# A change to a kernel

A Trainium2 kernel in raw Bass. Each change is traced through the code before it is run; then its result is given, and at the end why.

## The inputs

From the reference program:

~~~python
kernel_name = 'mk_decoder_preln_d1_seqx_r4_6ab490'
~~~

The reference program's inputs, by name, type and shape:

~~~text
x: float32 [8, 256, 512]
ctx_2048: float32 [8, 256, 512]
L0_attn_w_qkv: float32 [1536, 512]
L0_attn_w_out: float32 [512, 512]
L0_xattn_encoding: float32 [2, 1, 1, 512, 16]
L0_xattn_Wq: float32 [256, 256]
L0_xattn_bq: float32 [256]
L0_xattn_Wk: float32 [256, 256]
L0_xattn_bk: float32 [256]
L0_xattn_Wv: float32 [256, 256]
L0_xattn_bv: float32 [256]
L0_xattn_Wm: float32 [256, 256]
L0_xattn_bm: float32 [256]
L0_ffn_Wg: float32 [16, 512]
L0_ffn_W1: float32 [16, 352, 512]
L0_ffn_W3: float32 [16, 352, 512]
L0_ffn_W2: float32 [16, 512, 352]
L0_ffn_Ws1: float32 [704, 512]
L0_ffn_Ws3: float32 [704, 512]
L0_ffn_Ws2: float32 [512, 704]
~~~

## The kernel

This version passes the check below. Parts that the changes do not touch are left out, as marked.

~~~python
import numpy as np
import concourse.bass as bass
from concourse import mybir
from contextlib import ExitStack
P = 128
B, S, D = 8, 256, 512
T = B * S
NT = T // P
H = 16
G = 512
DC = D // P
HD = D // H
CH = S
CC = CH // P
XHD = CH // H
E, GR, EG = 16, 4, 4
# ... lines 17 to 19 left out
I = 352
IC = (I + P - 1) // P
IP = IC * P
I_ROWS = [min(P, I - c * P) for c in range(IC)]
EW = 2 * DC * I
WC = EW + IC * D
PIECES = [(c * 2 * I, 2 * I) for c in range(DC)] + [(EW + n * IC * D // 2, IC * D // 2) for n in range(2)]
NP = len(PIECES)
MAX_TILES = T * TOPK // P + E
TILES = 2 * ((MAX_TILES + 1) // 2) + 4
# ... lines 30 to 38 left out
QB, PB, PR = 96, 96, 97
F32 = mybir.dt.float32
F16 = mybir.dt.float16
# ... lines 42 to 47 left out
    def __init__(self, engine, sem, per_round=0, turn=0):
        self.engine, self.sem, self.n = engine, sem, 0
# ... lines 50 to 56 left out
def split_product(nc, out, lhs, rhs, chunks):
    last = None
    for c in range(chunks):
        for n, (a, b) in enumerate(PRODUCTS):
            last = nc.tensor.matmul(out, lhs(a, c), rhs(b, c), start=(c == 0 and n == 0),
                                    stop=(c == chunks - 1 and n == len(PRODUCTS) - 1))
    return last
def layer_norm(nc, name, x_sb, xn, ident, rows=None, source=None, before=lambda block: None, after=lambda block: None):
    with ExitStack() as ctx:
        sb = lambda n, s, d: ctx.enter_context(nc.sbuf_tensor(f"{name}_{n}", s, d))
        sem = lambda n: ctx.enter_context(nc.semaphore(f"{name}_{n}"))
# ... lines 68 to 73 left out
        turned = ctx.enter_context(nc.psum_tensor(f"{name}_turned", [P, 4, 2, DC, P], F16))
# ... lines 75 to 78 left out
        block = ctx.enter_context(nc.Block())
        @block.sync
        def _(sp):
            if source is not None:
                for q in range(4):
                    sp.dma_start(x_sb[:, 4 * q:4 * q + 4, :],
                                 source[4 * q:4 * q + 4].rearrange("t p d -> p t d")).then_inc(loaded[q], 16)
        before(block)
        @block.vector
        def _(dve):
# ... lines 89 to 105 left out
            def keep_rows(t):
                dve.wait_ge(low_ready, t + 1)
                nc.vector.tensor_copy(rows[:, t, :, :], pair[:, t % 4, :, :]).then_inc(row_kept, 1)
# ... lines 109 to 121 left out
        def _(act):
            act.wait_ge(moments_ready, 1)
            nc.scalar.activation(std[:, :], std[:, :], ACT.Sqrt).then_inc(std_ready, 1)
            def keep(t):
                act.wait_ge(turn_ready, t + 1)
                nc.scalar.activation(
                    xn[:, :, :, t * P:(t + 1) * P].rearrange("p h c n -> p (h c) n"),
                    turned[:, t % 4, :, :, :].rearrange("p h c n -> p (h c) n"), ACT.Copy).then_inc(stored, 1)
            for t in range(NT):
                act.wait_ge(norm_ready, t + 1)
                if t >= 4:
                    act.wait_ge(turn_ready, t - 3)
                    if rows is not None:
                        act.wait_ge(row_kept, t - 3)
                nc.scalar.activation(pair[:, t % 4, 0, :], norm[:, t % 4, :], ACT.Copy).then_inc(high_ready, 1)
                if t >= 2:
                    keep(t - 2)
            keep(NT - 2)
            keep(NT - 1)
        @block.tensor
        def _(pe):
            for t in range(NT):
                pe.wait_ge(low_ready, t + 1)
                if t >= 4:
                    pe.wait_ge(stored, t - 3)
                for h in range(2):
                    for c in range(DC):
                        last = nc.tensor.transpose(turned[:, t % 4, h, c, :],
                                                   pair[:, t % 4, h, c * P:(c + 1) * P], ident[:, :])
                last.then_inc(turn_ready, 1)
        after(block)
class WeightSplit:
    def __init__(self, nc, ctx):
        self.nc = nc
        self.loaded = [ctx.enter_context(nc.semaphore(f"split_loaded{n}")) for n in range(DC + 1)]
        self.high_ready = ctx.enter_context(nc.semaphore("split_high_ready"))
        self.low_ready = ctx.enter_context(nc.semaphore("split_low_ready"))
        self.loads, self.done = [0] * (DC + 1), 0
    def __call__(self, jobs, block=None):
# ... lines 161 to 167 left out
    def programs(self, block, jobs, arrived, done):
        nc, loaded, high_ready, low_ready = self.nc, self.loaded, self.high_ready, self.low_ready
        @block.sync
        def _(sp):
            for n, (dram, raw, _pair) in enumerate(jobs):
                sp.dma_start(raw, dram).then_inc(loaded[n], 16)
        @block.scalar
        def _(act):
            for n, (_dram, raw, pair) in enumerate(jobs):
                act.wait_ge(loaded[n], arrived[n])
                nc.scalar.activation(pair[0], raw, ACT.Copy).then_inc(high_ready, 1)
        @block.gpsimd
        def _(pool):
            for n, (_dram, raw, pair) in enumerate(jobs):
                pool.wait_ge(high_ready, done + n + 1)
                nc.gpsimd.tensor_tensor(pair[1], raw, pair[0], ALU.subtract).then_inc(low_ready, 1)
def self_attention(nc, split, x_sb, ident, x_dram, wqkv_dram, wout_dram, slot_rows, slot_outs, cleared):
    SCALE = float(HD) ** -0.5
    with ExitStack() as ctx:
        sb = lambda n, s, d: ctx.enter_context(nc.sbuf_tensor(f"sa_{n}", s, d))
        pb = lambda n, s, d: ctx.enter_context(nc.psum_tensor(f"sa_{n}", s, d))
        sem = lambda n: ctx.enter_context(nc.semaphore(f"sa_{n}"))
# ... lines 190 to 197 left out
        with ExitStack() as raws:
            raw = raws.enter_context(nc.sbuf_tensor("sa_raw", [P, DC, 3 * D], F32))
# ... lines 200 to 235 left out
            def _(pool):
                nc.gpsimd.memset(mask4[:, :, :], 0.0).then_inc(made, 1)
                nc.gpsimd.memset(mask2[:, :, :, :], 0.0).then_inc(made, 1)
                nc.gpsimd.memset(maskt[:, :, :], 0.0).then_inc(made, 1)
                nc.gpsimd.memset(identb[:, :], 0.0).then_inc(made, 1)
                nc.gpsimd.memset(ones[:, :], 1.0).then_inc(made_f, 1)
                nc.gpsimd.memset(zeros[:, :], 0.0).then_inc(made_f, 1)
                pool.wait_ge(made, 4)
                nc.gpsimd.affine_select(out=mask4[:, :, :], in_=mask4[:, :, :], compare_op=ALU.is_ge, fill=MASKED,
                                        base=0, pattern=[[0, 4], [-1, P]], channel_multiplier=1).then_inc(made_f, 1)
                nc.gpsimd.affine_select(out=mask2[:, :, 1, :], in_=mask2[:, :, 1, :], compare_op=ALU.is_ge, fill=MASKED,
                                        base=0, pattern=[[0, 2], [-1, P]], channel_multiplier=1).then_inc(made_f, 1)
                nc.gpsimd.affine_select(out=maskt[:, 0:3:2, :], in_=maskt[:, 0:3:2, :], compare_op=ALU.is_ge, fill=MASKED,
                                        base=0, pattern=[[0, 2], [1, P]], channel_multiplier=-1).then_inc(made_f, 1)
                nc.gpsimd.affine_select(out=identb[:, :], in_=identb[:, :], compare_op=ALU.not_equal, fill=1.0,
                                        base=0, pattern=[[-1, P]], channel_multiplier=1).then_inc(made_f, 1)
            @block.vector
            def _(dve):
                nc.vector.memset(ks[PB:PR, :, :], 1.0).then_inc(made_f, 1)
        block = ctx.enter_context(nc.Block())
        @block.tensor
        def _(pe):
            with pe.Fori(0, T // G) as g:
                def unit(u, lhs, rhs):
                    pe.wait_ge(proj_free, UNITS * g + u + 1)
                    split_product(nc, proj[:, u % 2, :], lhs, rhs, DC).then_inc(proj_done, 1)
# ... lines 262 to 268 left out
                for bb in range(2):
                    for hq in range(4):
                        for part in range(3):
# ... lines 272 to 279 left out
                            for k in range(heads):
                                h = 4 * hq + (2 * (part - 1) if part else 0) + k
                                last = nc.tensor.matmul(bank[:, k * keys:(k + 1) * keys],
# ... lines 283 to 285 left out
                            last.then_inc(score_done, 1)
# ... lines 287 to 290 left out
                for t in range(4):
                    last = nc.tensor.transpose(mtp[:, t * P:(t + 1) * P], nm[:, t, :], ident[:, :])
                last.then_inc(mt_done, 1)
                def transposed_scores(p):
# ... lines 295 to 297 left out
                    for i in range(2):
# ... lines 299 to 304 left out
                        last = nc.tensor.matmul(bank[:, S:S + P], ks[0:PR, h, k0 + P:k0 + S],
                                                qs[0:PR, h, k0 + P:k0 + S], start=False, stop=True,
                                                skip_group_check=True)
                    last.then_inc(st_done, 1)
                def values(qd):
# ... lines 310 to 315 left out
                    for out, values_of in zip(weighed(hq), (True, False)):
                        for kt in range(2):
                            for j in range(4):
# ... lines 319 to 322 left out
                                last = nc.tensor.matmul(out[j * HD:(j + 1) * HD, cols], lhs,
# ... lines 324 to 326 left out
                    last.then_inc(pv_done, 1)
# ... lines 328 to 339 left out
        def _(dve):
            dve.sem_inc(proj_free, 2)
            dve.sem_inc(norm_done, 1)
            with dve.Fori(0, T // G) as g:
                link = Chain(dve, dve_chain, DVE_LINKS, g)
                for u in range(2 * DC):
                    dve.wait_ge(high_ready, 2 * DC * g + u + 1)
                    nc.vector.tensor_tensor(qk[:, 1, u, :], proj[:, u % 2, :], qk[:, 0, u, :],
                                            ALU.subtract).then_inc(proj_free, 1)
                for t in range(4):
                    dve.wait_ge(proj_done, UNITS * g + 2 * DC + t + 1)
# ... lines 351 to 382 left out
        def _(act):
            with act.Fori(0, T // G) as g:
                for u in range(2 * DC):
                    act.wait_ge(proj_done, UNITS * g + u + 1)
                    nc.scalar.activation(qk[:, 0, u, :], proj[:, u % 2, :], ACT.Copy).then_inc(high_ready, 1)
                act.wait_ge(mt_done, g + 1)
                nc.scalar.activation(mt[:, :], pv[0:H, 0:G // 2].bitcast(F16), ACT.Copy).then_inc(mt_ready, 1)
                def high(hq):
                    act.wait_ge(norm_done, 4 * g + hq + 2)
                    nc.scalar.activation(yt[:, 0, hq, :], yf[:, hq % 2, :], ACT.Copy).then_inc(y_high, 1)
                for p in range(PAIRS):
                    act.wait_ge(st_done, PAIRS * g + p + 1)
                    if p >= 4:
                        act.wait_ge(pv_done, 8 * g + p // 2 - 1)
                    nc.scalar.activation(pt[:, p % 4, :, 0:3 * P], sc[:, 2 * (p % 2):2 * (p % 2) + 2, 0:3 * P],
                                         ACT.Exp, scale=SCALE).then_inc(exp_done, 1)
                    if p % 4 == 3 and p > 3:
                        high(p // 4 - 1)
                high(3)
        @block.gpsimd
        def _(pool):
            with pool.Fori(0, T // G) as g:
                for hq in range(4):
                    pool.wait_ge(y_high, 4 * g + hq + 1)
                    nc.gpsimd.tensor_tensor(yt[:, 1, hq, :], yf[:, hq % 2, :], yt[:, 0, hq, :],
                                            ALU.subtract).then_inc(y_low, 1)
            pool.wait_ge(cleared, 16 * (CLEARS + 1) * T // G)
        @block.sync
        def _(sp):
            with sp.Fori(0, T // G) as g:
                for side in range(2):
                    sp.wait_ge(proj_free, UNITS * g + 2 + DC * (side + 1))
                    for part in range(2):
                        sp.dma_start(scratch[part, side * D:(side + 1) * D].rearrange("(c p) n -> p c n", p=P),
                                     qk[:, part, side * DC:(side + 1) * DC, :]).then_inc(spilled, 16)
# ... lines 418 to 433 left out
def row_moments(nc, name, x_sb, mean, rstd, beside):
    with ExitStack() as ctx:
        sb = lambda n, s, d: ctx.enter_context(nc.sbuf_tensor(f"{name}_{n}", s, d))
        sem = lambda n: ctx.enter_context(nc.semaphore(f"{name}_{n}"))
# ... lines 438 to 441 left out
        block = ctx.enter_context(nc.Block())
        beside(block)
        @block.vector
        def _(dve):
            link = Chain(dve, dve_chain)
            for t in range(NT):
                link(nc.vector.bn_stats(stats[:, t, :], x_sb[:, t, :]))
            dve.wait_ge(dve_chain, NT)
            for t in range(NT):
                link(nc.vector.bn_aggr(moments[:, t, :], stats[:, t, :]))
            dve.wait_ge(dve_chain, 2 * NT)
            nc.vector.tensor_scalar(std[:, :], moments[:, :, 1], EPS, None, ALU.add).then_inc(moments_ready, 1)
            link(nc.vector.tensor_copy(mean[:, :], moments[:, :, 0]))
            dve.wait_ge(std_ready, 1)
            nc.vector.reciprocal(rstd[:, :], std[:, :])
        @block.scalar
        def _(act):
            act.wait_ge(moments_ready, 1)
            nc.scalar.activation(std[:, :], std[:, :], ACT.Sqrt).then_inc(std_ready, 1)
def cross_attention(nc, split, x_sb, ctx_dram, enc_dram, w_dram, b_dram, bv_dram, wm_dram, bm_dram, we_dram, we_pairs):
    SCALE = float(XHD) ** -0.5
    BANKS, QUADS = 4 * H, 16
    SR, TR, VR = 2, 3, 1
# ... lines 465 to 468 left out
    with ExitStack() as ctx:
        sb = lambda n, s, d: ctx.enter_context(nc.sbuf_tensor(f"ca_{n}", s, d))
        pb = lambda n, s, d: ctx.enter_context(nc.psum_tensor(f"ca_{n}", s, d))
        sem = lambda n: ctx.enter_context(nc.semaphore(f"ca_{n}"))
# ... lines 473 to 476 left out
        with ExitStack() as raws:
            raw = raws.enter_context(nc.sbuf_tensor("ca_raw", [P, 3, CC, CH], F32))
# ... lines 479 to 507 left out
        turned = sb("turned", [P, G // 32, 32], F32)
# ... lines 509 to 529 left out
        w_loaded, w_stored = [sem(f"w_loaded{k}") for k in range(3)], [sem(f"w_stored{k}") for k in range(2)]
# ... lines 531 to 534 left out
            def _(sp):
                for f in range(2):
                    for j in range(8):
                        sp.dma_start(freq[j * XHD:(j + 1) * XHD, f, :], enc_dram[f]).then_inc(loads, 16)
                sp.dma_start(bqk[:, :], b_dram).then_inc(loads, 16)
                sp.dma_start(bm[:, :], bm_dram).then_inc(loads, 16)
                sp.dma_start(bv[:, :, :].rearrange("p h d -> p (h d)"), bv_dram).then_inc(loads, 16)
                sp.wait_ge(loads, 16 * 19)
            @block.gpsimd
            def _(pool):
                nc.gpsimd.memset(identh[:, :], 0.0).then_inc(made, 1)
                nc.gpsimd.memset(va[:, :, :, :], 1.0).then_inc(signed, 1)
                nc.gpsimd.memset(quot[:, :, :], 0.0).then_inc(signed, 1)
                pool.wait_ge(made, 1)
                nc.gpsimd.affine_select(out=identh[:, :], in_=identh[:, :], compare_op=ALU.not_equal, fill=1.0,
                                        base=0, pattern=[[-1, P]], channel_multiplier=1).then_inc(signed, 1)
                nc.gpsimd.iota(signi[:, :], pattern=[[0, 1]], base=0, channel_multiplier=1).then_inc(made, 1)
            @block.vector
            def _(dve):
                one_pair = float(np.array([1, 1], np.float16).view(np.float32)[0])
                for tile, rows, value in ((qs, PB, 0.0), (ks, PR, one_pair)):
                    nc.vector.memset(tile[4 * XHD:rows, :, :, :].rearrange("p s h n -> p (s h n)").bitcast(F32), value
                                     ).then_inc(signed, 1)
                dve.wait_ge(made, 2)
                nc.vector.tensor_scalar(signi[:, :], signi[:, :], 1, None, ALU.bitwise_and).then_inc(made, 1)
                dve.wait_ge(made, 3)
                nc.vector.tensor_scalar(sign[:, :], signi[:, :], 2.0, -1.0, ALU.mult, ALU.add).then_inc(made, 1)
                dve.wait_ge(made, 4)
                dve.wait_ge(loads, 16 * 19)
                nc.vector.tensor_scalar(freq[:, 1, :], freq[:, 1, :], sign[:, 0:1], None, ALU.mult).then_inc(made, 1)
        block = ctx.enter_context(nc.Block())
# ... lines 566 to 577 left out
        def _(pe):
            def turn(b, s, attend, maxima, projects, _pairs):
# ... lines 580 to 613 left out
                def turn_maxima():
                    pe.wait_ge(neg_ready, c + 1)
                    mtp = sc[0:H, 0, 0:G // 2].bitcast(F16)
                    for t in range(4):
                        last = nc.tensor.transpose(mtp[:, t * P:(t + 1) * P], nm[:, t, :], identh[:, :])
                    last.then_inc(mt_done, 1)
# ... lines 620 to 627 left out
                def weigh_values(qd):
# ... lines 629 to 634 left out
                    for j in range(4):
                        last = nc.tensor.matmul(pv[j * 32:(j + 1) * 32, hq % VR, :], va[:, kt, 4 * hq + j, :],
                                                pt[:, (4 * qd + j) % 8, :], start=(kt == 0),
                                                stop=(kt == 3), skip_group_check=True, tile_position=(0, j * 32))
                    last.then_inc(pv_done, 1)
# ... lines 640 to 666 left out
        def _(dve):
            dve.sem_inc(turned_out, VR)
            dve.sem_inc(res_done, 2)
            def normalise(j, c):
                nc.vector.tensor_scalar(norm[:, j, :], x_sb[:, 2 * c + j, :], mean[:, bass.ds(2 * c + j, 1)],
                                        rstd[:, bass.ds(2 * c + j, 1)], ALU.subtract, ALU.mult).then_inc(norm_ready, 1)
            for j in range(CC):
                normalise(j, 0)
            def turn(b, s, attend, maxima, projects, pairs):
# ... lines 676 to 692 left out
                def divide(hq):
# ... lines 694 to 697 left out
                    link.then_wait(nc.vector.reciprocal(rden[:, :], turned[:, :, XHD]))
# ... lines 699 to 743 left out
        def _(act):
            def split_piece(b, m):
                n = PIECES[m % NP][1]
                act.wait_ge(w_loaded[m % 3], 16 * (WP // 3 * b + m // 3 + 1))
                act.wait_ge(w_stored[m % 2], 16 * (WP // 2 * b + m // 2 + 1))
                nc.scalar.activation(wpair[:, m % 2, 0, 0:n], wraw[:, m % 3, 0:n], ACT.Copy).then_inc(w_high, 1)
            def x_high_part(j, c):
                act.wait_ge(norm_ready, 2 * c + j + 1)
                nc.scalar.activation(xn[:, 0, j, :], norm[:, j, :], ACT.Copy).then_inc(x_high, 1)
            def c_high_part(f, parity, used):
# ... lines 754 to 756 left out
                nc.scalar.activation(cx[:, parity, 0, :, :], rawc[:, :, :], ACT.Copy).then_inc(c_high, 1)
            act.sem_inc(w_stored[0], 16)
            act.sem_inc(w_stored[1], 16)
# ... lines 760 to 762 left out
            def turn(b, s, attend, maxima, projects, pairs):
# ... lines 764 to 770 left out
                def high_part(u):
# ... lines 772 to 774 left out
                    nc.scalar.activation(qk[:, 0, u, :], tf[:, u, :], ACT.Copy).then_inc(high_ready, 1)
                def y_high_part(hq):
                    act.wait_ge(norm_done, 4 * b + hq + 1)
                    nc.scalar.activation(yt[:, 0, hq, :], yf[:, hq % 2, :], ACT.Copy).then_inc(y_high, 1)
# ... lines 779 to 794 left out
                if maxima:
                    act.wait_ge(mt_done, c + 1)
                    nc.scalar.activation(mt[:, :], sc[0:H, 0, 0:G // 2].bitcast(F16), ACT.Copy).then_inc(mt_ready, 1)
# ... lines 798 to 803 left out
        def _(pool):
# ... lines 805 to 811 left out
            pool.sem_inc(w_low, 1)
# ... lines 813 to 848 left out
        def _(sp):
# ... lines 850 to 852 left out
            def load_piece(b, m):
                at, n = PIECES[m % NP]
                sp.dma_start(wraw[:, m % 3, 0:n], we_dram[2 * b + m // NP, :, at:at + n]).then_inc(w_loaded[m % 3], 16)
            def store_piece(b, m):
                at, n = PIECES[m % NP]
# ... lines 858 to 898 left out
            for k in range(2):
                sp.wait_ge(w_stored[k], 16 * (WP // 2 * B + 1))
                sp.wait_ge(w_loaded[k], 16 * (WP // 3 * B + 1))
class SharedExpert:
# ... lines 903 to 905 left out
    def __init__(self, nc, ctx, name, expert, xn, we_dram, sems, turn, beside):
        self.nc, self.xn, self.turn = nc, xn, turn
        self.units, self.tiles = turn * self.HIDDEN, turn * NT
        sb = lambda n, s, d: ctx.enter_context(nc.sbuf_tensor(f"{name}_{n}", s, d))
        pb = lambda n, s, d: ctx.enter_context(nc.psum_tensor(f"{name}_{n}", s, d))
        pair = sb("pair", [P, 2, WC], F16)
        halves = [(0, EW), (EW, WC)]
        with nc.sbuf_tensor(f"{name}_raw", [P, WC], F32) as raw:
# ... lines 914 to 920 left out
        self.ab = pb("ab", [P, 2, 2, G], F32)
# ... lines 922 to 926 left out
    def semaphores(nc, ctx):
        return [ctx.enter_context(nc.semaphore(f"sh_{n}"))
# ... lines 929 to 940 left out
    def tensor(self, pe, between=lambda g: None):
        nc = self.nc
        if self.turn == 0:
            pe.sem_inc(self.lin_done, 2)
        def hidden(g):
            for c in range(IC):
                n, rows = g * IC + c, I_ROWS[c]
                pe.wait_ge(self.lin_done, self.units + n + 1)
                for j in range(2):
                    last = split_product(nc, self.ab[0:rows, n % 2, j, :],
                                         lambda a, d: self.up[:, a, d, j, c * P:c * P + rows],
                                         lambda b, d: self.xn[:, b, d, g * G:(g + 1) * G], DC)
                last.then_inc(self.ab_done, 1)
        hidden(0)
        for g in range(self.ROUNDS):
# ... lines 956 to 959 left out
            for t in range(4):
                n = 4 * g + t
                if n >= 2:
                    pe.wait_ge(self.added, self.tiles + n - 1)
                split_product(nc, self.yp[:, n % 2, :],
                              lambda a, c: self.ht[0:I_ROWS[c], g % 2, a, c, t * P:(t + 1) * P],
                              lambda b, c: self.down[0:I_ROWS[c], b, c, :], IC).then_inc(self.y_done, 1)
    def scalar(self, act):
        nc = self.nc
        for n in range(self.HIDDEN):
            g, c, rows, k = n // IC, n % IC, I_ROWS[n % IC], n % 2
            act.wait_ge(self.ab_done, self.units + n + 1)
# ... lines 972 to 974 left out
            nc.scalar.activation(self.lin[0:rows, k, :], self.ab[0:rows, k, 1, :], ACT.Copy).then_inc(self.lin_done, 1)
            self.wait_product(act, n)
            if g >= 2:
                act.wait_ge(self.y_done, self.tiles + 4 * (g - 1))
# ... lines 979 to 992 left out
    def add(self, dve, x_sb, tile):
        dve.wait_ge(self.y_done, self.tiles + tile + 1)
        self.nc.vector.tensor_tensor(x_sb[:, tile, :], self.yp[:, tile % 2, :], x_sb[:, tile, :],
                                     ALU.add).then_inc(self.added, 1)
def route_and_share(nc, split, sems, ident, x_sb, xn, rows, route, wg_dram, we_dram, slot_rows, cleared):
    with ExitStack() as ctx:
        sb = lambda n, s, d: ctx.enter_context(nc.sbuf_tensor(f"ro_{n}", s, d))
        pb = lambda n, s, d: ctx.enter_context(nc.psum_tensor(f"ro_{n}", s, d))
        sem = lambda n: ctx.enter_context(nc.semaphore(f"ro_{n}"))
        raw = sb("raw", [P, DC, E], F32)
        wg = sb("wg", [P, 2, DC, E], F16)
        router = (wg_dram.rearrange("(c p) e -> p c e", p=P), raw[:, :, :], (wg[:, 0], wg[:, 1]))
        normalise = lambda jobs: layer_norm(nc, "fx_ln", x_sb, xn, ident, rows=rows,
                                            before=lambda block: split([router] + jobs, block))
        shared = SharedExpert(nc, ctx, "sh0", E, xn, we_dram, sems, 0, normalise)
        logits = pb("logits", [P, NT, E], F32)
        places = pb("places", [P, 2, NT, E], F32)
        lg = sb("lg", [P, NT, E], F32)
        s = sb("s", [P, NT, E], F32)
        col = sb("col", [P, NT], F32)
        gs = sb("gs", [P, NT, GR], F32)
        cmp = sb("cmp", [P, NT, E, E], BF16)
        eq = sb("eq", [P, NT, E, E], BF16)
        rank = sb("rank", [P, NT, E], F32)
        before = sb("before", [P, E, E], BF16)
        earlier = sb("earlier", [P, P], BF16)
        every = sb("every", [P, P], BF16)
        chosen = sb("chosen", [P, NT, E], F32)
        chosen16 = sb("chosen16", [P, NT, E], BF16)
        tile_base = sb("tile_base", [P, NT + 1, E], F32)
        totals = sb("totals", [P, NT, E], F32)
        counts = sb("counts", [P, E], I32)
        tiles = sb("tiles", [P, E], F32)
        ends = sb("ends", [P, E], F32)
        base = sb("base", [P, E], F32)
        ones = sb("ones", [P, E], F32)
        slot1 = sb("slot1", [P, NT, E], F32)
        top = sb("top", [P, NT, 8], F32)
        hit = sb("hit", [P, NT, E], F32)
        tile_no = sb("tile_no", [1, TILES], F32)
        passed = sb("passed", [1, TILES, E], F32)
        owner = sb("owner", [1, TILES], F32)
        packed = sb("packed", [1, TILES], F32)
# ... lines 1036 to 1038 left out
        block = ctx.enter_context(nc.Block())
        @block.gpsimd
        def _(pool):
            nc.gpsimd.memset(before[:, :, :], 1.0).then_inc(made, 1)
            nc.gpsimd.memset(earlier[:, :], 1.0).then_inc(made, 1)
            nc.gpsimd.memset(every[:, :], 1.0).then_inc(made, 1)
            nc.gpsimd.iota(tile_no[:, :], pattern=[[1, TILES]], base=0, channel_multiplier=0,
                           allow_small_or_imprecise_dtypes=True).then_inc(made, 1)
            pool.wait_ge(made, 4)
            nc.gpsimd.affine_select(out=before[:, :, :], in_=before[:, :, :], compare_op=ALU.is_gt, fill=0.0,
                                    base=0, pattern=[[1, E], [-1, E]], channel_multiplier=0).then_inc(made, 1)
            nc.gpsimd.affine_select(out=earlier[:, :], in_=earlier[:, :], compare_op=ALU.is_gt, fill=0.0,
                                    base=0, pattern=[[1, P]], channel_multiplier=-1).then_inc(made, 1)
            sends = [(t, k) for t in range(NT) for k in range(TOPK)]
            for n in range(shared.by_pool):
                shared.product(pool, nc.gpsimd, n)
                shared.low_part(pool, nc.gpsimd, n)
            pool.wait_ge(routed, 1)
            for t, k in sends:
                nc.gpsimd.indirect_dma_start(
                    out=slot_rows, out_offset=bass.IndirectOffsetOnAxis(ap=route["index"][:, t, k:k + 1], axis=0),
                    in_=rows[:, t, :, :].rearrange("p h d -> p (h d)"), in_offset=None).then_inc(sent, 16)
            pool.wait_ge(sent, 16 * len(sends))
        @block.tensor
        def _(pe):
            for t in range(NT):
                last = split_product(nc, logits[:, t, :], lambda a, c: xn[:, a, c, t * P:(t + 1) * P],
                                     lambda b, c: wg[:, b, c, :], DC)
            last.then_inc(logits_ready, 1)
            def between(g):
                if g != 0:
                    return
                pe.wait_ge(masks_ready, 1)
                flat = chosen16[:, :, :].rearrange("p t e -> p (t e)")
                nc.tensor.matmul(places[:, 0, :, :].rearrange("p t e -> p (t e)"), earlier[:, :], flat,
                                 start=True, stop=True)
                nc.tensor.matmul(places[:, 1, :, :].rearrange("p t e -> p (t e)"), every[:, :], flat,
                                 start=True, stop=True).then_inc(placed, 1)
            shared.tensor(pe, between)
        @block.vector
        def _(dve):
# ... lines 1080 to 1084 left out
            bc = col[:, :].rearrange("p (t o) -> p t o", o=1).to_broadcast([P, NT, E])
# ... lines 1086 to 1110 left out
            ranks(lg[:, :, :], E)
# ... lines 1112 to 1121 left out
            step(nc.vector.tensor_copy(tiles[:, :], counts[:, :]))
            step(nc.vector.tensor_scalar(tiles[:, :], tiles[:, :], 1.0, None, ALU.max))
            step(nc.vector.tensor_tensor_scan(ends[:, :], ones[:, :], tiles[:, :], 0.0, ALU.mult, ALU.add))
            step(nc.vector.tensor_tensor(base[:, :], ends[:, :], tiles[:, :], ALU.subtract))
            step(nc.vector.tensor_scalar(base[:, :], base[:, :], float(P), 1.0, ALU.mult, ALU.add))
            step(nc.vector.tensor_tensor(slot1[:, :, :], places[:, 0, :, :], tile_base[:, 0:NT, :], ALU.add))
            step(nc.vector.tensor_tensor(slot1[:, :, :], slot1[:, :, :],
                                         base[:, :].rearrange("p (o e) -> p o e", o=1).to_broadcast([P, NT, E]), ALU.add))
            step(nc.vector.tensor_tensor(slot1[:, :, :], slot1[:, :, :], chosen[:, :, :], ALU.mult))
            for t in range(NT):
                link(nc.vector.max(top[:, t, :], slot1[:, t, :]))
            dve.wait_ge(chain, link.n)
            step(nc.vector.tensor_scalar(route["index"][:, :, :], top[:, :, 0:TOPK], -1.0, None, ALU.add))
            nc.vector.memset(hit[:, :, :], 0.0).then_inc(routed, 1)
            for t in range(4):
                shared.add(dve, x_sb, t)
            dve.wait_ge(routed, 1)
            for k in range(TOPK):
                tk = top[:, :, k:k + 1].to_broadcast([P, NT, E])
                step(nc.vector.tensor_tensor(hit[:, :, :], slot1[:, :, :], tk, ALU.is_equal))
                step(nc.vector.tensor_tensor(hit[:, :, :], hit[:, :, :], s[:, :, :], ALU.mult))
                step(nc.vector.reduce_sum(route["weight"][:, :, k], hit[:, :, :], AX.X))
            step(nc.vector.tensor_copy(route["ends"][:, :], ends[0:1, :]))
            step(nc.vector.tensor_tensor(
                passed[:, :, :], tile_no[:, :].rearrange("p (t o) -> p t o", o=1).to_broadcast([1, TILES, E]),
                ends[0:1, :].rearrange("p (o e) -> p o e", o=1).to_broadcast([1, TILES, E]), ALU.is_ge))
            step(nc.vector.reduce_sum(owner[:, :], passed[:, :, :], AX.X))
            step(nc.vector.tensor_scalar(owner[:, :], owner[:, :], float(E - 1), None, ALU.min))
            step(nc.vector.scalar_tensor_tensor(packed[:, 0:TILES - 2], owner[:, 2:TILES], float(OWNER),
                                                owner[:, 1:TILES - 1], ALU.mult, ALU.add))
            step(nc.vector.scalar_tensor_tensor(packed[:, 0:TILES - 2], packed[:, 0:TILES - 2], float(OWNER),
                                                owner[:, 0:TILES - 2], ALU.mult, ALU.add))
            step(nc.vector.tensor_copy(route["owners"][:, 0:TILES - 2], packed[:, 0:TILES - 2]))
            step(nc.vector.tensor_scalar(route["pairs"][:, :], ends[0:1, E - 1:E], 1.0, None, ALU.add))
            step(nc.vector.tensor_scalar(route["pairs"][:, :], route["pairs"][:, :], 1, None, ALU.arith_shift_right))
            for g in range(1, shared.ROUNDS):
                for n in range(g * IC + IC, min(g * IC + 2 * IC, shared.HIDDEN)):
                    shared.product(dve, nc.vector, n)
                    shared.low_part(dve, nc.vector, n)
                for t in range(4 * g, 4 * g + 4):
                    shared.add(dve, x_sb, t)
        @block.scalar
        def _(act):
            act.wait_ge(shifted, 1)
            nc.scalar.activation(s[:, :, :], lg[:, :, :], ACT.Exp).then_inc(exped, 1)
            shared.scalar(act)
def routed_experts(nc, ident, route, we_pairs, slot_rows, slot_outs, jobs):
    with ExitStack() as ctx:
        sb = lambda n, s, d: ctx.enter_context(nc.sbuf_tensor(f"re_{n}", s, d))
        pb = lambda n, s, d: ctx.enter_context(nc.psum_tensor(f"re_{n}", s, d))
        sem = lambda n: ctx.enter_context(nc.semaphore(f"re_{n}"))
# ... lines 1173 to 1179 stand in the diff
        hp = sb("hp", [P, 2, 2, I], F16)
        ht = sb("ht", [P, 2, 2 * IC, P], F16)
# ... lines 1182 to 1194 stand in the diff
        def turns(engine):
# ... lines 1196 to 1236 stand in the diff
                        nc, ab[:, s, j, 0:I], lambda a, c: xt[:, s, a * DC + c, :],
                        lambda b, c: up[:, bass.ds(slot, 1), b, c, j, :].rearrange("p o i -> p (o i)"), DC)
                last.then_inc(ab_done, 1)
            def turn_hidden(s, tile):
                pe.wait_ge(h_low, tile + 1)
                pe.wait_ge(ht_ready, tile + 1)
                for h in range(2):
                    for c in range(IC):
                        last = nc.tensor.transpose(ht_ps[0:I_ROWS[c], h * IC + c, :],
                                                   hp[:, s, h, c * P:c * P + I_ROWS[c]], ident[:, :])
                last.then_inc(h_turned, 1)
            def output(s, slot, tile):
                pe.wait_ge(ht_ready, tile + 2)
                pe.wait_ge(ys_ready, tile + 1)
                split_product(
                    nc, yp[:, s, :], lambda a, c: ht[0:I_ROWS[c], s, a * IC + c, :],
                    lambda b, c: down[0:I_ROWS[c], bass.ds(slot, 1), b, c, :].rearrange("p o d -> p (o d)"), IC
                ).then_inc(y_done, 1)
# ... lines 1255 to 1296 stand in the diff
                    act.wait_ge(ab_done, tile + 1)
# ... lines 1298 to 1305 stand in the diff
        @block.vector
        def _(dve):
            dve.sem_inc(ht_ready, 1)
            dve.sem_inc(ys_ready, 2)
            for s in range(2):
                dve.sem_inc(y_stored[s], 16)
            nc.vector.memset(ht_ps[:, :, :].rearrange("p c n -> p (c n)").bitcast(F32), 0.0).then_inc(clean, 1)
            n = turns(dve)
            with dve.Fori(0, n) as i:
                for s in range(2):
                    tile = 2 * i + s
                    dve.wait_ge(gate_ready, tile + 1)
                    nc.vector.tensor_tensor(hf[:, s, :], ab[:, s, 1, 0:I], gate[:, s, :], ALU.mult).then_inc(h_ready, 1)
                    dve.wait_ge(h_high, tile + 1)
                    nc.vector.tensor_tensor(hp[:, s, 1, :], hf[:, s, :], hp[:, s, 0, :], ALU.subtract).then_inc(h_low, 1)
                    dve.wait_ge(h_turned, tile + 1)
                    dve.wait_ge(y_done, tile + 1)
                    nc.vector.tensor_copy(ht[:, s, :, :], ht_ps[:, 0:2 * IC, :]).then_inc(ht_ready, 1)
                    dve.wait_ge(y_done, tile + 3)
                    dve.wait_ge(y_stored[s], 16 * i + 16)
                    nc.vector.tensor_copy(ys[:, s, :], yp[:, s, :]).then_inc(ys_ready, 1)
# ... lines 1327 to 1333 stand in the diff
    with ExitStack() as ctx:
        sb = lambda n, s, d: ctx.enter_context(nc.sbuf_tensor(f"co_{n}", s, d))
        sem = lambda n: ctx.enter_context(nc.semaphore(f"co_{n}"))
        shared = SharedExpert(nc, ctx, "sh1", E + 1, xn, we_dram, sems, 1, routed)
        yg = sb("yg", [P, RING, D], F32)
        fetched = [sem(f"fetched{r}") for r in range(RING)]
        used, ready, stored = sem("used"), sem("ready"), sem("stored")
        fetches = [(t, k) for t in range(NT) for k in range(TOPK)]
        block = ctx.enter_context(nc.Block())
        @block.gpsimd
        def _(pool):
            for m, (t, k) in enumerate(fetches):
                if m >= RING:
                    pool.wait_ge(used, m - RING + 1)
                nc.gpsimd.indirect_dma_start(
                    out=yg[:, m % RING, :], out_offset=None, in_=slot_outs,
                    in_offset=bass.IndirectOffsetOnAxis(ap=route["index"][:, t, k:k + 1], axis=0)
                ).then_inc(fetched[m % RING], 16)
        @block.tensor
        def _(pe):
            shared.tensor(pe)
        @block.scalar
        def _(act):
            shared.scalar(act)
        @block.vector
        def _(dve):
            def combine(count):
                for m in order[:count]:
                    t, k = fetches[m]
                    dve.wait_ge(fetched[m % RING], 16 * (m // RING + 1))
                    nc.vector.scalar_tensor_tensor(x_sb[:, t, :], yg[:, m % RING, :], route["weight"][:, t, k:k + 1],
                                                   x_sb[:, t, :], ALU.mult, ALU.add).then_inc(used, 1)
                    dve.wait_ge(used, m + 1)
                del order[:count]
            order = list(range(len(fetches)))
            for g in range(shared.ROUNDS + 1):
# ... lines 1370 to 1374 left out
                if g >= 1:
                    for t in range(4 * g - 4, 4 * g):
                        dve.wait_ge(used, len(fetches) - len(order))
                        shared.add(dve, x_sb, t)
                        dve.wait_ge(shared.added, shared.tiles + t + 1)
            combine(len(order))
        @block.sync
        def _(sp):
            for t in range(0, NT, 4):
                sp.wait_ge(used, TOPK * (t + 4))
                sp.wait_ge(shared.added, shared.tiles + t + 4)
                sp.dma_start(out_dram[t:t + 4].rearrange("t p d -> p t d"), x_sb[:, t:t + 4, :]).then_inc(stored, 16)
            sp.wait_ge(stored, 16 * (NT // 4))
def decoder_block(nc, a):
    with ExitStack() as ctx:
        sb = lambda n, s, d: ctx.enter_context(nc.sbuf_tensor(n, s, d))
        x_sb = sb("x_sb", [P, NT, D], F32)
        ident = sb("ident", [P, P], F16)
# ... lines 1393 to 1395 left out
        we_pairs = nc.dram_tensor("we_pairs", (E, P, 2, WC), F16).ap()
        slot_rows = nc.dram_tensor("slot_rows", (TILES * P, 2 * D), F16).ap()
        slot_outs = nc.dram_tensor("slot_outs", (TILES * P, D), F32).ap()
        with nc.Block() as block:
            @block.gpsimd
            def _(pool):
                nc.gpsimd.memset(ident[:, :], 0.0).then_inc(made, 1)
                pool.wait_ge(made, 1)
                nc.gpsimd.affine_select(out=ident[:, :], in_=ident[:, :], compare_op=ALU.not_equal, fill=1.0,
                                        base=0, pattern=[[-1, P]], channel_multiplier=1).then_inc(made, 1)
        self_attention(nc, split, x_sb, ident, a["x"], a["wqkv"], a["wout"], slot_rows, slot_outs, cleared)
        cross_attention(nc, split, x_sb, a["ctx"], a["enc"], a["wx"], a["bx"], a["bv"], a["wm"], a["bm"], a["we"], we_pairs)
        with ExitStack() as ffn:
            sf = lambda n, s, d: ffn.enter_context(nc.sbuf_tensor(n, s, d))
            xn = sf("fx_xn", [P, 2, DC, T], F16)
            sems = SharedExpert.semaphores(nc, ffn)
            route = {
                "index": sf("fx_index", [P, NT, TOPK], I32),
                "weight": sf("fx_weight", [P, NT, TOPK], F32),
                "owners": sf("fx_owners", [1, TILES], I32),
                "ends": sf("fx_ends", [1, E], I32),
                "pairs": sf("fx_pairs", [1, 1], I32),
            }
            with nc.sbuf_tensor("fx_rows", [P, NT, 2, D], F16) as rows:
                route_and_share(nc, split, sems, ident, x_sb, xn, rows, route, a["wg"], a["we"], slot_rows, cleared)
            combine_and_share(nc, sems, x_sb, xn, route, a["we"], slot_outs, a["out"],
                              lambda jobs: routed_experts(nc, ident, route, we_pairs, slot_rows, slot_outs, jobs))
def laid_out(inputs):
    get = lambda k: np.asarray(inputs[k])
    heads = lambda m: m.reshape(XHD, H, *m.shape[1:]).swapaxes(0, 1).reshape(CH, *m.shape[1:])
    pad = lambda m, axis: np.concatenate(
        [m, np.zeros([IP - I if n == axis else s for n, s in enumerate(m.shape)], m.dtype)], axis)
# ... lines 1428 to 1431 left out
    both = lambda routed, shared: np.concatenate([routed, shared.reshape(SH, I, D)])
    up = np.stack([both(get(f"L0_ffn_W{n}"), get(f"L0_ffn_Ws{n}")) for n in (1, 3)], 1)
    up = up.reshape(EA, 2, I, DC, P).transpose(0, 4, 3, 1, 2).reshape(EA, P, EW)
    w2s = get("L0_ffn_Ws2").T.reshape(SH, I, D)
    down = pad(np.concatenate([get("L0_ffn_W2").swapaxes(1, 2), w2s]), 1)
    down = down.reshape(EA, IC, P, D).transpose(0, 2, 1, 3).reshape(EA, P, IC * D)
    out = {
        "x": get("x").reshape(NT, P, D),
        "ctx": get("ctx_2048").reshape(NT, P, D),
# ... lines 1441 to 1452 left out
def kernel(**inputs):
# ... lines 1454 to 1459 left out
    args["out"] = nc.dram_tensor("out", (NT, P, D), F32, kind="ExternalOutput").ap()
    decoder_block(nc, args)
    r = run_bass_kernel_spmd(nc, [arrays], core_ids=[0])
    return r.results[0]["out"].reshape(B, S, D)
~~~

## The check

Each version is built for the chip and then run in the instruction-level simulator with its race detector on. The run must end, and the outputs must be finite and agree with the reference within bounds. A version can fail by a data race, a semaphore race, a deadlock, NaN or inf, wrong values, a read of memory that it has not written, or a refusal by the build. The simulator fills memory that was never written with NaN and refuses most reads of bytes that still belong to an earlier tile.

## Change 1, to the kernel above

~~~diff
--- before.py
+++ after.py
@@ -1173,7 +1173,6 @@
         w = sb("w", [P, 2, 2, WC], F16)
         up = w[:, :, :, 0:EW].rearrange("p s h (c j i) -> p s h c j i", c=DC, j=2)
         down = w[:, :, :, EW:WC].rearrange("p s h (c d) -> p s h c d", c=IC)
-        xr = sb("xr", [P, 2, 2 * D], F16)
         xt = sb("xt", [P, 2, 2 * DC, P], F16)
         gate = sb("gate", [P, 2, I], F32)
         hf = sb("hf", [P, 2, I], F32)
@@ -1182,13 +1181,11 @@
         ys = sb("ys", [P, 2, D], F32)
         waited = sb("waited", [P, 4], F32)
         ab = pb("ab", [P, 2, 2, G], F32)
-        xt_ps = pb("xt_ps", [P, 2 * DC, P], F16)
         ht_ps = pb("ht_ps", [P, 2 * DC, P], F16)
         yp = pb("yp", [P, 2, D], F32)
         w_loaded, jobs_loaded, jobs_done = sem("w_loaded"), sem("jobs_loaded"), sem("jobs_done")
         x_loaded, y_stored = [sem("x_loaded0"), sem("x_loaded1")], [sem("y_stored0"), sem("y_stored1")]
-        x_turned, xt_ready, ab_done, gate_ready, h_ready = (
-            sem("x_turned"), sem("xt_ready"), sem("ab_done"), sem("gate_ready"), sem("h_ready"))
+        ab_done, gate_ready, h_ready, slot_free = sem("ab_done"), sem("gate_ready"), sem("h_ready"), sem("slot_free")
         h_high, h_low, h_turned, ht_ready, y_done, ys_ready, clean = (
             sem("h_high"), sem("h_low"), sem("h_turned"), sem("ht_ready"), sem("y_done"), sem("ys_ready"), sem("clean"))
         block = ctx.enter_context(nc.Block())
@@ -1196,41 +1193,46 @@
             return engine.value_load(route["pairs"][0:1, 0:1], min_val=1, max_val=(TILES - 4) // 2)
         @block.sync
         def _(sp):
+            tiles = slot_rows.rearrange("(t p) n -> t p n", p=P)
+            def turn_rows(s, tile):
+                sp.dma_start_transpose(xt[:, s, :, :], tiles[bass.ds(tile, 1)].rearrange("o p n -> (o p) n")
+                                       ).then_inc(x_loaded[s], 16)
+            for s in range(2):
+                turn_rows(s, s)
+            n = turns(sp)
+            with sp.Fori(0, n) as i:
+                for s in range(2):
+                    sp.wait_ge(ab_done, 2 * i + s + 1)
+                    sp.sem_inc(slot_free, 1)
+                    turn_rows(s, 2 * i + 2 + s)
+        @block.gpsimd
+        def _(pool):
             def load(e, slot):
-                sp.dma_start(w[:, slot, :, :], we_pairs[e]).then_inc(w_loaded, 16)
+                pool.dma_start(w[:, slot, :, :], we_pairs[e]).then_inc(w_loaded, 16)
             load(0, 0)
-            sp.wait_ge(w_loaded, 16)
+            pool.wait_ge(w_loaded, 16)
             load(1, 1)
             for dram, raw, _pair in jobs:
-                sp.dma_start(raw, dram).then_inc(jobs_loaded, 16)
-            with sp.Fori(1, E // 2) as i:
-                for k in range(2):
-                    sp.wait_ge(w_loaded, 32 * i + 16 * k)
-                    done = sp.value_load(route["ends"][0:1, bass.ds(2 * i + k - 2, 1)], min_val=0, max_val=TILES)
-                    sp.wait_ge(y_done, done + 2)
-                    load(2 * i + k, k)
-            sp.wait_ge(w_loaded, 16 * E)
-        @block.gpsimd
-        def _(pool):
+                pool.dma_start(raw, dram).then_inc(jobs_loaded, 16)
             pool.wait_ge(jobs_loaded, 16 * len(jobs))
             for n, (_dram, raw, pair) in enumerate(jobs):
                 nc.gpsimd.tensor_copy(pair[0], raw).then_inc(jobs_done, 1)
                 pool.wait_ge(jobs_done, n + 1)
                 nc.gpsimd.tensor_tensor(pair[1], raw, pair[0], ALU.subtract)
+            with pool.Fori(1, E // 2) as i:
+                for k in range(2):
+                    pool.wait_ge(w_loaded, 32 * i + 16 * k)
+                    done = pool.value_load(route["ends"][0:1, bass.ds(2 * i + k - 2, 1)], min_val=0, max_val=TILES)
+                    pool.wait_ge(y_done, done + 2)
+                    load(2 * i + k, k)
+            pool.wait_ge(w_loaded, 16 * E)
         @block.tensor
         def _(pe):
             pe.sem_inc(y_done, 2)
             pe.sem_inc(h_ready, 1)
-            def turn_rows(s, bank_free, arrived):
-                pe.wait_ge(x_loaded[s], arrived)
-                if bank_free is not None:
-                    pe.wait_ge(xt_ready, bank_free)
-                for c in range(2 * DC):
-                    last = nc.tensor.transpose(xt_ps[:, c, :], xr[:, s, c * P:(c + 1) * P], ident[:, :])
-                last.then_inc(x_turned, 1)
-            def hidden(s, slot, arrived, tile):
+            def hidden(s, slot, arrived, turned, tile):
                 pe.wait_ge(w_loaded, arrived)
-                pe.wait_ge(xt_ready, tile + 1)
+                pe.wait_ge(x_loaded[s], turned)
                 pe.wait_ge(h_ready, tile)
                 for j in range(2):
                     last = split_product(
@@ -1255,42 +1257,28 @@
             slot_of = lambda owners, d: (owners >> (4 * d)) & 1
             arrival_of = lambda owners, d: ((owners >> (4 * d)) & (OWNER - 1)) * 16 + 16
             n = turns(pe)
-            turn_rows(0, None, 16)
             pe.wait_ge(clean, 1)
             owners = pe.value_load(route["owners"][0:1, 0:1], min_val=0, max_val=OWNER ** 3 - 1)
             first = slot_of(owners, 0)
             pe.wait_ge(w_loaded, arrival_of(owners, 0))
-            pe.wait_ge(xt_ready, 1)
+            pe.wait_ge(x_loaded[0], 16)
             for j in range(2):
                 last = split_product(
                     nc, ab[:, 0, j, 0:I], lambda a, c: xt[:, 0, a * DC + c, :],
                     lambda b, c: up[:, bass.ds(first, 1), b, c, j, :].rearrange("p o i -> p (o i)"), DC)
             last.then_inc(ab_done, 1)
-            turn_rows(1, 1, 16)
             with pe.Fori(0, n) as i:
                 owners = pe.value_load(route["owners"][0:1, bass.ds(2 * i, 1)], min_val=0, max_val=OWNER ** 3 - 1)
                 at = [slot_of(owners, d) for d in range(3)]
                 arrived = [arrival_of(owners, d) for d in (1, 2)]
                 for s in range(2):
                     tile = 2 * i + s
-                    hidden(1 - s, at[s + 1], arrived[s], tile + 1)
+                    hidden(1 - s, at[s + 1], arrived[s], 16 * i + 16 + 16 * s, tile + 1)
                     turn_hidden(s, tile)
-                    turn_rows(s, tile + 2, 16 * i + 32)
                     output(s, at[s], tile)
         @block.scalar
         def _(act):
-            def load(s, tile):
-                act.dma_start(xr[:, s, :], slot_rows.rearrange("(t p) n -> t p n", p=P)[tile]
-                              ).then_inc(x_loaded[s], 16)
-            def keep_rows(s, tile):
-                act.wait_ge(x_turned, tile + 1)
-                nc.scalar.activation(xt[:, s, :, :], xt_ps[:, :, :], ACT.Copy).then_inc(xt_ready, 1)
-            load(0, 0)
-            load(1, 1)
             n = turns(act)
-            for s in range(2):
-                keep_rows(s, s)
-                load(s, s + 2)
             with act.Fori(0, n) as i:
                 for s in range(2):
                     tile = 2 * i + s
@@ -1298,8 +1286,6 @@
                     nc.scalar.activation(gate[:, s, :], ab[:, s, 0, 0:I], ACT.Silu).then_inc(gate_ready, 1)
                     act.wait_ge(h_ready, tile + 2)
                     nc.scalar.activation(hp[:, s, 0, :], hf[:, s, :], ACT.Copy).then_inc(h_high, 1)
-                    keep_rows(s, tile + 2)
-                    load(s, tile + 4)
                     act.wait_ge(ys_ready, tile + 3)
                     act.dma_start(slot_outs.rearrange("(t p) n -> t p n", p=P)[tile], ys[:, s, :]
                                   ).then_inc(y_stored[s], 16)
@@ -1327,7 +1313,7 @@
             for s in range(2):
                 dve.wait_ge(y_stored[s], 16 * n + 16)
                 nc.vector.memset(waited[:, 2 * s:2 * s + 1], 0.0)
-                dve.wait_ge(x_loaded[s], 16 * n + 32)
+                dve.wait_ge(x_loaded[s], 16 * n + 16)
                 nc.vector.memset(waited[:, 2 * s + 1:2 * s + 2], 0.0)
 def combine_and_share(nc, sems, x_sb, xn, route, we_dram, slot_outs, out_dram, routed):
     RING = 8
~~~

### Trace

1. Hunks in order.
 - `xr` (SBUF) and `xt_ps` (one PSUM bank) go. Semaphores `x_turned` and `xt_ready` go, and `slot_free` comes.
 - SP no longer loads weights. It issues `dma_start_transpose` from `slot_rows` into `xt[:, s]`, incrementing `x_loaded[s]`.
 - Pool takes over the `w` loads and the `jobs` loads, and its expert loop follows the job splitting.
 - PE loses `turn_rows`; `hidden` waits on `x_loaded[s] >= turned`.
 - ACT loses the `xr` loads and `keep_rows`.
 - DVE's final `x_loaded` wait goes from `16 * n + 32` to `16 * n + 16`.

2. Legality of the transpose. The source is `slot_rows`, F16 in DRAM, one tile being [128, 1024]. The destination is `xt[:, s, :, :]`, F16 in SBUF, [128, 8, 128], 2048 bytes per partition. The Trainium skill's DMA page asks for an HWDGE issuer, an SBUF destination, a 2-byte dtype, a partition count that is a multiple of 16 and 32-byte alignment. SP is HWDGE, 128 is a multiple of 16, and `s` steps 2048 bytes. The offset `bass.ds(tile, 1)` is a register value inside the loop. The skill does not say that a transposing DMA refuses one, so a small build risk stays open.

3. Does the layout match the matmuls? The old code put column `c * P + p` of row n at `xt[p, s, c, n]`, c from 0 to 7. A 1024 by 128 transpose, with its 1024 rows folded over 8 blocks of 128 partitions, has the same form. PE reads `xt[:, s, a * DC + c, :]`, where high halves are columns 0 to 511 and low halves 512 to 1023, as `rows[:, t]` with "p h d -> p (h d)" wrote them. The shape [128, 8, 128] admits that reading directly.

4. SP counts against PE, first trips. Before the loop tile 0 goes to slot 0 and tile 1 to slot 1, so each `x_loaded[s]` reaches 16. PE's prologue waits `x_loaded[0] >= 16`, computes tile 0, and `ab_done` is 1. SP at i=0, s=0 waits `ab_done >= 1`, then loads tile 2 into slot 0. PE at i=0, s=0 calls `hidden(1, ..., 16, 1)`, needing `x_loaded[1] >= 16`, which tile 1 supplies; `ab_done` becomes 2. SP at s=1 waits for 2 and loads tile 3 into slot 1. PE at s=1 calls `hidden(0, ..., 32, 2)`, needing `x_loaded[0] >= 32`: tile 2, the second load of slot 0.

5. Middle trip i=3. SP loads tile 8 into slot 0 after `ab_done >= 7`, that is after tile 6, the last reader of slot 0. PE at s=0 needs `x_loaded[1] >= 64`: slot 1 has had tiles 1, 3, 5 and 7, four loads. At s=1 it needs `x_loaded[0] >= 80`: tiles 0, 2, 4, 6 and 8, five loads. The write after read on `xt` is held by the increment on the last matmul. The skill's TensorE page states that matmuls complete in program order, so that increment covers both `j` products.

6. Last trip. SP ends with tiles 2n and 2n+1, having waited at most `ab_done >= 2n`. PE ends at tile 2n, so `ab_done` ends at 2n+1 and SP is never stranded. Each slot gets n+1 loads, 16n+16, matching DVE's new final wait; tile 2n+1, which PE never reads, is covered there too. With `max_val=(TILES - 4) // 2`, the highest tile is at most TILES-3, within `slot_rows`.

7. Can two DMAs fill one `x_loaded[s]` together? A second load into slot s needs `ab_done` of the tile in that slot, which needs PE to have seen the earlier load's full count. Only one is in flight per semaphore. Two transposes may run at once, but both from SP; the skill's corruption warning concerns two different streams. Pool's DMAs here are plain copies. `slot_free` is only incremented, so no wait can be met wrongly by it.

8. Source bytes. `slot_rows` is scattered by Pool in the routing block, which ends with `pool.wait_ge(sent, 16 * len(sends))`; the clears end with Pool's wait on `cleared` in the attention block. The transposes belong to a later Block, so written bytes are read.

9. Pool's weight loop. `load(0, 0)`, a wait for 16, `load(1, 1)`, the job DMAs, the wait for all jobs, the splitting, then the loop. At i=1, k=0: `w_loaded >= 32`, `ends[0]`, `y_done >= ends[0] + 2`, load expert 2 into slot 0. At k=1: `w_loaded >= 48`, `ends[1]`, expert 3 into slot 1. At i=7, k=1: `w_loaded >= 240`, expert 15, then 256. `y_done` starts at 2, so after tile t it is t+3, and `ends + 2` means every tile of the old expert is finished. Can the splitting ahead of the loop block it? It waits only for `jobs_loaded` and `jobs_done`, both produced by Pool's own earlier issues. PE may idle for expert 2, with no cycle.

10. Pool DMA operands: `w` is F16 from F16 `we_pairs`; the jobs pass the same raw operands as on SP. A weight row is 2 * 4352 * 2 = 17408 contiguous bytes per partition, so few descriptors. `ends` is written by DVE in the earlier block.

11. Removed waits: did `x_turned` or `xt_ready` guard other buffers? Take `hp[:, s, 0]`, rewritten by ACT for tile 2 after PE's `turn_hidden` of tile 0. ACT now has only `h_ready >= 4`. DVE issues that increment in tile 2, after passing `h_turned >= 1` for tile 0 in its own program. The order holds. `hp[:, s, 1]` is written by DVE after the same wait.

12. Other buffers of the slot. `ab[:, s]` for tile T is written after `h_ready >= T`, meaning DVE has finished tile T-2, itself after ACT's `gate_ready`. ACT reads bank j=0 and DVE bank j=1, each 512 fp32, so no shared bank. `gate` is rewritten after ACT's own earlier `h_ready` wait. `hf` is rewritten after DVE passed `h_high` for that slot. `ht_ps` stays on `ht_ready >= tile + 1` and `clean`, `ht` on `y_done`, `yp` on `ys_ready`. Every one survives.

13. Space: SBUF loses `xr` (4 KiB per partition) and PSUM drops from 8 banks to 7 in this context. No name of a removed buffer or semaphore remains in the printed new lines.

14. Weighing. No ordering or count fault was found. The riskiest new access is the transposing DMA that overwrites `xt[:, s]` while PE works; `sp.wait_ge(ab_done, 2 * i + s + 1)` closes it on one side and `pe.wait_ge(x_loaded[s], turned)` on the other. What remains is whether the builder takes a register offset and a three-dimensional destination for this DMA. The forecast is a pass.

Verdict before the run: it passes the check (chance of passing: 83 in 100).

### Result

The version passed the check. It also gave the right result on a Trainium2 chip.

## Why change 1 passed

A near version failed with a semaphore race:

~~~text
SemaphoreRace: PE (I-12200) waits for semaphore $223 re_x_loaded0 >= 16, which can be met by SP (I-12032) (incremented it to 16) and also by SP (I-12069) (incremented it to 32): on hardware the wait may pass after either.
~~~

From that version to this one (the hunks that bear on the fault; 6 others are left out):

~~~diff
--- before.py
+++ after.py
@@ -1196,14 +1195,15 @@
         def _(sp):
             tiles = slot_rows.rearrange("(t p) n -> t p n", p=P)
-            def turn_rows(slot, s, tile):
-                sp.dma_start_transpose(xt[:, bass.ds(slot, 1), :, :].rearrange("p o c n -> p (o c) n"),
-                                       tiles[bass.ds(tile, 1)].rearrange("o p n -> (o p) n")).then_inc(x_loaded[s], 16)
+            def turn_rows(s, tile):
+                sp.dma_start_transpose(xt[:, s, :, :], tiles[bass.ds(tile, 1)].rearrange("o p n -> (o p) n")
+                                       ).then_inc(x_loaded[s], 16)
             for s in range(2):
-                turn_rows(s, s, s)
+                turn_rows(s, s)
             n = turns(sp)
             with sp.Fori(0, n) as i:
                 for s in range(2):
-                    sp.wait_ge(ab_done, 2 * i + s)
-                    turn_rows(((i + 1) & 1) * 2 + s, s, 2 * i + 2 + s)
+                    sp.wait_ge(ab_done, 2 * i + s + 1)
+                    sp.sem_inc(slot_free, 1)
+                    turn_rows(s, 2 * i + 2 + s)
         @block.gpsimd
         def _(pool):
~~~

The change could most easily have broken at the refill of `xt[:, s]`: `x_loaded[s]` counts successive transposes into one slot, and PE waits for successive totals of it. `sp.wait_ge(ab_done, 2 * i + s + 1)` keeps this right. SP issues the load of tile 2i+2+s only after PE finished the `ab` products of tile 2i+s, and PE reached that tile by passing its own `x_loaded[s]` wait. So at most one load per semaphore is in flight, and the slot has no reader left.

The near version waited `ab_done, 2 * i + s`. At i=0, s=0 that is 0, so tile 2's load was issued while tile 0's could still be running, both counting on `x_loaded[0]`. A four-slot `xt` kept the bytes apart but not the counts. The message reports this: PE's wait for `re_x_loaded0 >= 16` can be met by one SP DMA bringing 16 or by another bringing 32; likely these are the loads of tiles 0 and 2. The DMA page gives the reason: engines finish independently, and two DMAs in flight on one semaphore can fill a count before the first has landed.

`slot_free` is incremented and never waited on in the printed lines; the ordering comes from the `ab_done` wait.

The trace in hindsight. The forecast was right. Step 7 decided it: a second load into slot s needs PE to have passed the earlier load's full count; steps 4 to 6 supply the counts, which recount correctly (16 and 32 at i=0, 64 and 80 at i=3, 16n+16 at the end). Step 12 is false in "`ab[:, s]` for tile T is written after `h_ready >= T`, meaning DVE has finished tile T-2": PE starts `h_ready` at 1, so T means T-1 DVE increments, tiles 0 to T-2, of the `hf` product only, not all of DVE's work on the tile. That product is the last read of `ab`, so the conclusion stands. Step 11 is false in "ACT now has only `h_ready >= 4`": ACT also waits `ab_done >= 3` for tile 2, and `ys_ready` in the tiles before it; the order it derives from `h_ready` holds all the same. The result settles steps 2 and 3: the register offset and the [128, 8, 128] destination are accepted and give right values, on the chip too.

To carry over. When a change moves repeated DMA loads onto a per-slot semaphore, check that each load is issued only after the consumer has passed the previous load's full count, or after a wait for that load's completion; extra buffer slots do not separate the counts.
